# A change to a kernel

A Trainium2 kernel in raw Bass. Each change is traced through the code before it is run; then its result is given, and at the end why.

## The inputs

From the reference program:

~~~python
kernel_name = 'mk_prb_d1_jaxref_r4_38bd3c'
_drawn_inputs = setup_inputs
def setup_inputs(seed: int=0):
    np.random.seed(seed)
    _w = jnp.asarray
    def _L0_attn_setup():
        import jax, jax.numpy as jnp
        import numpy as np
        K_FACTOR = 0.5
        key = jax.random.key(seed)
        k1, k2, k3, k4 = jax.random.split(key, 4)
        B, S, H, I = (1, 512, 1024, 2752)
        x = jax.random.normal(k1, (B, S, H), dtype=jnp.float32)
        w_gate = jax.random.normal(k2, (I, H), dtype=jnp.float32) * 0.02
        w_up = jax.random.normal(k3, (I, H), dtype=jnp.float32) * 0.02
        w_down = jax.random.normal(k4, (H, I), dtype=jnp.float32) * 0.02
        return {'x': x, 'w_gate': w_gate, 'w_up': w_up, 'w_down': w_down}
    _L0_attn_in = _L0_attn_setup()
    def _L0_ffn_setup():
        import jax, jax.numpy as jnp
        import numpy as np
        HID, INT, LAT, NE, K = (1024, 2048, 512, 8, 2)
        LN_EPS = 1e-05
        def _layernorm(x, gamma, beta):
            mu = jnp.mean(x, axis=-1, keepdims=True)
            var = jnp.var(x, axis=-1, keepdims=True)
            return (x - mu) * jax.lax.rsqrt(var + LN_EPS) * gamma + beta
        key = jax.random.key(seed)
        ks = jax.random.split(key, 8)
        s = lambda d: 1.0 / np.sqrt(d)
        return {'hidden_states': jax.random.normal(ks[0], (4, 512, HID), jnp.float32), 'gate_w': jax.random.normal(ks[1], (HID, NE), jnp.float32) * s(HID), 'up_w': jax.random.normal(ks[2], (HID, INT), jnp.float32) * s(HID), 'down_w': jax.random.normal(ks[3], (INT, HID), jnp.float32) * s(INT), 'fc1_w': jax.random.normal(ks[4], (HID, LAT), jnp.float32) * s(HID), 'fc2_w': jax.random.normal(ks[5], (LAT, HID), jnp.float32) * s(LAT), 'expert_w': jax.random.normal(ks[6], (LAT, LAT), jnp.float32), 'ln_gamma': jnp.ones((HID,), jnp.float32), 'ln_beta': jnp.zeros((HID,), jnp.float32)}
    _L0_ffn_in = _L0_ffn_setup()
    _d = {'L0_attn_x': _L0_attn_in['x'], 'L0_attn_w_gate': _L0_attn_in['w_gate'], 'L0_attn_w_up': _L0_attn_in['w_up'], 'L0_attn_w_down': _L0_attn_in['w_down'], 'L0_ffn_gate_w': _L0_ffn_in['gate_w'], 'L0_ffn_up_w': _L0_ffn_in['up_w'], 'L0_ffn_down_w': _L0_ffn_in['down_w'], 'L0_ffn_fc1_w': _L0_ffn_in['fc1_w'], 'L0_ffn_fc2_w': _L0_ffn_in['fc2_w'], 'L0_ffn_expert_w': _L0_ffn_in['expert_w'], 'L0_ffn_ln_gamma': _L0_ffn_in['ln_gamma'], 'L0_ffn_ln_beta': _L0_ffn_in['ln_beta']}
    _x0 = _d['L0_attn_x']
    _d['L0_attn_x'] = jax.random.normal(jax.random.fold_in(jax.random.key(seed), 1), (4, 512, 1024), dtype=_x0.dtype)
    del _x0
    return _d
def setup_inputs(seed=0):
    import zlib
    import numpy as np
    out = dict(_drawn_inputs(seed))
    spreads = {'L0_ffn_ln_gamma': (1.0, 0.2), 'L0_ffn_ln_beta': (0.0, 0.1)}
    factors = {}
    for name, (base, spread) in spreads.items():
        noise = np.random.default_rng([zlib.crc32(name.encode()), seed]).standard_normal(out[name].shape)
        drawn = base * np.exp(spread * noise) if base else spread * noise
        out[name] = jnp.asarray(drawn.astype(out[name].dtype))
    for name, factor in factors.items():
        out[name] = (out[name] * factor).astype(out[name].dtype)
    return out
~~~

## The kernel

This version passes the check below. Parts that the changes do not touch are left out, as marked.

~~~python
from contextlib import ExitStack
import numpy as np
import concourse.bass as bass
from concourse import mybir
F32 = mybir.dt.float32
F32R = mybir.dt.float32r
I32 = mybir.dt.int32
U8 = mybir.dt.uint8
BF16 = mybir.dt.bfloat16
I16 = mybir.dt.int16
ALU = mybir.AluOpType
ACT = mybir.ActivationFunctionType
AX = mybir.AxisListType
P = 128
N = 512
TOKENS, HID = 2048, 1024
GATED, SHARED, LATENT, EXPERTS = 2752, 2048, 512, 8
KEPT = GATED - GATED // 2
EPS = 1e-5
TILES = N // P
BLOCKS = TOKENS // N
HK = HID // P
LK = LATENT // P
GK = -(-GATED // P)
# ... lines 25 to 39 stand in the diff
for _s, (_name, _n) in enumerate(STEPS):
    START[_name], END[_name], SET[_name] = _m, _m + _n - 1, _s % 2
    _m += _n
GRANULES = _m
ENDS = sorted(END.values())
# ... lines 45 to 50 stand in the diff
    FILLED[key] = len(FILLED)
# ... lines 52 to 61 stand in the diff
for _t in range(TILES):
    _fill(("out", 0, _t), _t)
for _t in range(TILES):
    for _h in range(2):
        _fill(("token", _t, _h), 2 * (_t % 2) + _h)
# ... lines 67 to 74 stand in the diff
    bank, use = USE[key]
# ... lines 76 to 102 stand in the diff
            return ctx.enter_context(nc.sbuf_tensor(name, shape, dt))
        def over(name, shape, dt, offset):
            return nc.alloc_sbuf_tensor_at(name, shape, dt, offset=offset)
# ... lines 106 to 128 stand in the diff
        junk_v = sb("junk_v", [P, GK, P], U8)
        junk_s = sb("junk_s", [P, GK, P], BF16)
# ... lines 131 to 140 left out
        top = sb("top", [P, TILES, 8], F32)
# ... lines 142 to 147 left out
        banks = [ctx.enter_context(nc.psum_tensor(f"bank{i}", [P, N], F32)) for i in range(8)]
        raw_loaded = [sem(f"raw_loaded{i}") for i in range(RING)]
# ... lines 150 to 152 left out
        hi_ready = sem("hi_ready")
        lo_ready = sem("lo_ready")
        granule_used = sem("granule_used")
        bank_filled = sem("bank_filled")
        bank_emptied = [sem(f"bank_emptied{i}") for i in range(8)]
        operand_hi = sem("operand_hi")
        hidden_lo = sem("hidden_lo")
        silu_done = sem("silu_done")
        signs_done = sem("signs_done")
        mag_ready = sem("mag_ready")
        route_ready = sem("route_ready")
# ... lines 164 to 169 stand in the diff
        prod_ready = sem("prod_ready")
        norm_step = sem("norm_step")
        std_ready = sem("std_ready")
        apply_step = sem("apply_step")
        tokens_ready = sem("tokens_ready")
        stored = sem("stored")
        def source(m):
# ... lines 177 to 193 stand in the diff
            n = P if k < GK - 1 else LAST
            return w_down[k * P:k * P + n, i * N:(i + 1) * N], n, N
        def rows_of(t):
            return rows[:, t % 2, :]
        block = ctx.enter_context(nc.Block())
        @block.sync
# ... lines 200 to 218 stand in the diff
                    load_granule(m + RING)
# ... lines 220 to 226 stand in the diff
                        if m == TOKENS_LOAD[t]:
                            if t < 2:
                                sp.wait_ge(apply_step, b * 4 * TILES + 4 * (t + 3))
# ... lines 230 to 232 left out
                for t in range(TILES):
                    bank, value = emptied(b, ("out", 1, t))
# ... lines 235 to 240 left out
            sp.wait_ge(stored, 16 * (TILES * BLOCKS + 1))
        @block.gpsimd
        def _(pool):
            pool.memset(ident[:, :], 0.0).then_inc(ident_ready, 1)
# ... lines 245 to 274 stand in the diff
                act.activation(std[:, t:t + 1], var[:, t:t + 1], ACT.Sqrt).then_inc(std_ready, 1)
            def count(b, k, n, t):
# ... lines 277 to 281 left out
            def turn_tokens(t, fills):
                for h in range(2):
                    act.wait_ge(bank_filled, fills[h])
                    half = HK // 2
                    act.activation(tok[0][:, h * half:(h + 1) * half, t * P:(t + 1) * P],
                                   banks[2 * (t % 2) + h][:, :].rearrange("p (k n) -> p k n", n=P),
# ... lines 288 to 297 stand in the diff
                        act.wait_ge(bank_filled, filled(b, (*name, t)))
                        if i < GC - 1:
                            act.activation(mag[:, 4 * i:4 * i + 4, t, :],
                                           banks[bank][:, :].rearrange("p (k n) -> p k n", n=P),
                                           ACT.Silu).then_inc(bank_emptied[bank], 1)
                        else:
# ... lines 304 to 332 stand in the diff
                        if m - n in SEARCH_AT:
                            count(b, SEARCH_AT[m - n], n, t)
                    for t in range(TILES):
                        if m == NORM_AT[t]:
                            standard(TILES + 8 * b + t, t)
                        if m == TOKENS_AT[t]:
# ... lines 339 to 349 stand in the diff
                pe.matmul(out, left[0], right[0], start=first, stop=False)
                pe.matmul(out, left[0], right[1], start=False, stop=False)
                return pe.matmul(out, left[1], right[0], start=False, stop=last)
            def wait_bank(b, key):
                bank, value = emptied(b, key)
                pe.wait_ge(bank_emptied[bank], value - 1)
            def turn_token(t):
                for h in range(2):
                    for k in range(HK // 2):
                        last = pe.transpose(banks[2 * (t % 2) + h][:, k * P:(k + 1) * P],
# ... lines 360 to 370 stand in the diff
                m = START[name] + k
                _, n, width = source(m)
                r = m % RING
                pe.wait_ge(lo_ready, b * GRANULES + m + 1)
# ... lines 375 to 385 stand in the diff
                if kind == "out" and i == 0:
                    bank, value = emptied(b, ("turn", 0, k))
                    pe.wait_ge(bank_emptied[bank], value)
                right = [part[0:n, r, 0:width] for part in w]
                for t in range(TILES):
# ... lines 391 to 394 left out
                    if kind in ("gate", "up"):
                        last = product(out[:, 0:width], [p[:, k, s] for p in tok], right, k == 0, k == count - 1)
# ... lines 397 to 407 stand in the diff
                if k < count - 1:
                    last.then_inc(granule_used, 1)
            for s in bank_emptied:
# ... lines 411 to 429 stand in the diff
                            t = TURN_AFTER.index(k)
                            pe.wait_ge(tokens_ready, TILES * (b + 1) + t + 1)
# ... lines 432 to 435 left out
        def _(dve):
# ... lines 437 to 448 left out
            def normalise(e, t, loads):
                dve.wait_ge(rows_loaded[t % 2], 16 * loads)
                moments(e, t, rows_of(t))
                inverse(e, t)
                dve.tensor_scalar(rows_of(t), rows_of(t), mv[:, t, 0:1], rstd[:, t:t + 1], ALU.subtract,
                                  ALU.mult).then_inc(tokens_ready, 1)
            def turn_tokens(t, highs):
                for h in range(2):
                    half = HK // 2
                    bank = 2 * (t % 2) + h
                    s = slice(t * P, (t + 1) * P)
                    dve.wait_ge(operand_hi, highs + h + 1)
# ... lines 461 to 471 stand in the diff
                        bank, value = emptied(b, ("gate", c, t))
                        dve.wait_ge(bank_emptied[bank], value)
# ... lines 474 to 477 left out
                for i, (ks, ns) in enumerate(parts):
                    dve.tensor_scalar(positive[:, ks, :, ns], mag[:, ks, :, ns], 0.0, 2.0, ALU.is_ge,
                                      ALU.mult).then_inc(signs_done, 1)
                    dve.wait_ge(signs_done, b * (GC + 1) + c + i + 1)
                    bits = mag[:, ks, :, ns].bitcast(I32)
                    dve.tensor_scalar(bits, bits, 0x7FFFFFFF, None, ALU.bitwise_and).then_inc(mag_ready, 1)
# ... lines 484 to 493 stand in the diff
                if kind == "gate":
                    read_gate(b, i)
# ... lines 496 to 509 stand in the diff
                        over_bank, over_value = emptied(b, ("routed" if i < 2 else "shared", i % 2, t))
                        dve.wait_ge(bank_emptied[over_bank], over_value)
                        dve.tensor_tensor(acc[:, t, cols], banks[bank][:, :], acc[:, t, cols],
# ... lines 513 to 543 stand in the diff
                dve.wait_ge(search, at)
                dve.scalar_tensor_tensor(out=step[:, :], in0=cnt[:, :], scalar=float(PAD + 1), in1=cand[:, :],
                                         op0=ALU.is_le, op1=ALU.mult).then_inc(search, 1)
# ... lines 547 to 558 left out
            def drop_ties(b):
# ... lines 560 to 574 left out
                with dve.If(excess > 0):
# ... lines 576 to 591 left out
                    for t in range(TILES):
# ... lines 593 to 598 left out
                                                 op0=ALU.is_le, op1=ALU.mult)
                        dve.drain()
# ... lines 601 to 619 stand in the diff
                    dve.wait_ge(bank_filled, filled(b, ("out", i, t)))
# ... lines 621 to 623 left out
            def apply_norm(b, t):
                at = (b * TILES + t) * 4
# ... lines 626 to 633 left out
                dve.tensor_tensor(acc[:, t, :], acc[:, t, :], rows_of(t), ALU.add).then_inc(apply_step, 1)
            dve.sem_inc(norm_step, 1)
# ... lines 636 to 653 stand in the diff
                            settle(b, SEARCH_AT[m] - 1)
                        search_bit(b, SEARCH_AT[m])
# ... lines 656 to 663 stand in the diff
                                bank, value = emptied(b, ("shared", i, t))
                                dve.wait_ge(bank_emptied[bank], value)
# ... lines 666 to 669 left out
                        if m == TOKENS_AT[t]:
# ... lines 671 to 680 stand in the diff
                    if m == OUT1 + RING:
                        add_out(b, 0)
                add_out(b, 1)
def kernel(**inputs):
    import concourse.bacc as bacc
    from concourse.bass_utils import run_bass_kernel_spmd
# ... lines 687 to 702 stand in the diff
~~~

## The check

Each version is built for the chip and then run in the instruction-level simulator with its race detector on. The run must end, and the outputs must be finite and agree with the reference within bounds. A version can fail by a data race, a semaphore race, a deadlock, NaN or inf, wrong values, a read of memory that it has not written, or a refusal by the build. The simulator fills memory that was never written with NaN and refuses most reads of bytes that still belong to an earlier tile.

## Change 1, to the kernel above

~~~diff
--- before.py
+++ after.py
@@ -25,15 +25,15 @@
 LAST = GATED - (GK - 1) * P
 PAD = P - LAST
 GC = -(-GATED // N)
-GATE_TAIL = GATED - (GC - 1) * N
+TAIL = GATED - (GC - 1) * N
 SC = SHARED // N
 RING = 4
 BITS = 31
 STEPS = [(("gate", c), HK) for c in range(GC)]
-STEPS += [(("latent", 0), HK), (("hidden", 0), HK), (("expert", 0), LK), (("hidden", 1), HK),
+STEPS += [(("latent", 0), HK), (("hidden", 0), HK), (("hidden", 1), HK),
           (("routed", 0), LK), (("routed", 1), LK), (("shared", 0), HK), (("shared", 1), HK),
           (("hidden", 2), HK), (("hidden", 3), HK), (("shared", 2), HK), (("shared", 3), HK)]
-STEPS += [(("up", c), HK) for c in range(GC)]
+STEPS += [(("up", c), HK) for c in range(GC - 1)]
 STEPS += [(("out", 0), GK), (("out", 1), GK)]
 START, END, SET = {}, {}, {}
 _m = 0
@@ -45,6 +45,7 @@
 INNER = GRANULES - len(STEPS)
 TURN_AFTER = [5, 9, 13, 17]
 AHEAD = 4
+TURN_LEAD = 5
 FILLED, USE = {}, {}
 USES = [0] * 8
 def _fill(key, bank):
@@ -52,10 +53,11 @@
     USE[key] = (bank, USES[bank])
     USES[bank] += 1
 for _name, _n in STEPS[:-2]:
+    if _name == ("up", GC - 2):
+        for _c in range(AHEAD):
+            _fill(("turn", 0, _c), _c)
     for _t in range(TILES):
         _fill((*_name, _t), 4 * SET[_name] + _t)
-for _c in range(AHEAD):
-    _fill(("turn", 0, _c), 4 + _c % 4)
 for _k in range(GK):
     if _k + AHEAD < GK:
         _fill(("turn", 0, _k + AHEAD), 4 + (_k + AHEAD) % 4)
@@ -67,8 +69,13 @@
 for _t in range(TILES):
     _fill(("out", 1, _t), 4 + _t)
 FILLS = len(FILLED)
-FIRST_FILLS = 2 * TILES
-FIRST_USES = [2, 2, 2, 2, 0, 0, 0, 0]
+FIRST = [("token", 0), ("token", 1), ("weights", 0), ("token", 2), ("token", 3), ("weights", 1)]
+FIRST_AT, _m = {}, 0
+for _key in FIRST:
+    FIRST_AT[_key] = _m
+    _m += 2 if _key[0] == "token" else LK
+FIRST_FILLS = _m
+FIRST_USES = [2, 2, 2, 2, 2, 2, 2, 2]
 def filled(b, key):
     return FIRST_FILLS + b * FILLS + FILLED[key] + 1
 def emptied(b, key):
@@ -76,27 +83,52 @@
     return bank, 1 + FIRST_USES[bank] + b * USES[bank] + use + 1
 def released(b, m):
     return RING + b * INNER + sum(1 for x in range(m + 1) if x not in ENDS)
+UP0, OUT0, OUT1 = START[("up", 0)], START[("out", 0)], START[("out", 1)]
+HIGH_FROM = {"latent": 0, "hidden": LK, "turn": LK + SC * TILES, "token": LK + SC * TILES + GK}
+HIGHS = LK + SC * TILES + GK + 2 * TILES
+def highs(b, kind, n):
+    return 2 * TILES + b * HIGHS + HIGH_FROM[kind] + n
 READ_AT = {END[name] + RING: name for name, _ in STEPS if name[0] not in ("up", "out")}
-READ_UP_AT = {END[("up", c)] + (RING if c < GC - 1 else 1): ("up", c) for c in range(GC)}
-SEARCH_FROM = END[("gate", GC - 1)] + RING + 1
-UP0, OUT0, OUT1 = START[("up", 0)], START[("out", 0)], START[("out", 1)]
-SEARCH_AT = {SEARCH_FROM: 0}
+READ_UP_AT = {END[("up", c)] + (RING if c < GC - 2 else 1): ("up", c) for c in range(GC - 1)}
+SEARCH_AT = {END[("gate", GC - 1)] + RING + 1: 0}
 while len(SEARCH_AT) < BITS:
-    SEARCH_AT[max(SEARCH_AT) + (4 if max(SEARCH_AT) < UP0 else 3)] = len(SEARCH_AT)
-SEARCH_END = max(SEARCH_AT) + 3
-PRODUCT_AT = {max(SEARCH_END + 6 + g, END[("up", g)] + RING + 1): g for g in range(GC - 1)}
-PRODUCT_AT[OUT0 + 1] = GC - 1
+    _last = max(SEARCH_AT)
+    SEARCH_AT[_last + (3 if _last >= UP0 or len(SEARCH_AT) % 2 else 4)] = len(SEARCH_AT)
+SEARCH_FROM, SEARCH_END = min(SEARCH_AT), max(SEARCH_AT) + 3
+MASK_AT = {SEARCH_END + 1: 0, SEARCH_END + 2: 1, SEARCH_END + 3: 2, SEARCH_END + 4: GC - 1}
+MASK_AT[max(SEARCH_END + 5, END[("up", 3)] + RING + 1)] = 3
+MASK_AT[OUT0 + 2] = 4
+GATED_AT = {OUT0 - TURN_LEAD + c: c for c in range(GK)}
+TURNED_AT = {OUT0 - TURN_LEAD + 3 + c: c for c in range(AHEAD)}
+TURNED_AT.update({OUT0 + c: c for c in range(AHEAD, GK)})
+assert len(GATED_AT) == GK and len(MASK_AT) == GC
+SQUARE_AT = {END[("hidden", i)] + RING + t: (i, t) for i in range(SC) for t in range(TILES)}
+GPSIMD_HI = [m for m in range(SEARCH_FROM, OUT0) if m % 3 == 1]
 NORM_AT = [OUT0 + 2 + 3 * t for t in range(TILES)]
 TOKENS_AT = [OUT0 + 18, OUT0 + 20, OUT1 + 10, OUT1 + 14]
-RESIDUAL_LOAD = [UP0 + 8, UP0 + 9, NORM_AT[0] + 3, NORM_AT[1] + 3]
+RESIDUAL_LOAD = [UP0 + 10, UP0 + 11, NORM_AT[0] + 3, NORM_AT[1] + 3]
 TOKENS_LOAD = [OUT0 + 14, OUT0 + 15, OUT1 + 7, OUT1 + 11]
 VECTOR_TILES = (0, 1)
 SCALAR_TILES = tuple(t for t in range(TILES) if t not in VECTOR_TILES)
 NV, NS = len(VECTOR_TILES), len(SCALAR_TILES)
+def scalar_his(b, m):
+    return b * (GRANULES - len(GPSIMD_HI)) + sum(1 for x in range(m + 1) if x not in GPSIMD_HI)
+def ring_slot_free(eng, raw_loaded, granule_used, bank_filled, b, m):
+    eng.wait_ge(raw_loaded[m % RING], 16 * (b * (GRANULES // RING) + m // RING + 1))
+    before = m - RING
+    if before == -1:
+        eng.wait_ge(bank_filled, FIRST_FILLS + b * FILLS)
+    elif before < 0:
+        eng.wait_ge(granule_used, b * INNER + RING + before + 2)
+    elif before in ENDS:
+        name = next(s for s in END if END[s] == before)
+        eng.wait_ge(bank_filled, filled(b, (*name, TILES - 1)))
+    else:
+        eng.wait_ge(granule_used, released(b, before))
 def searched(k):
     return 1 + k * (3 + NV)
 SEARCHES = searched(BITS) + TILES + 4
-def program(nc, x, w_gate, w_up, w_down, up_w, down_w, fc1_w, expert_w, fc2_w, gamma, beta, y):
+def program(nc, x, w_gate, w_up, w_down, up_w, down_w, fc1_w, expert_w, fc2_w, gamma, beta, routed_w, y):
     ctx = ExitStack()
     with ctx:
         def sb(name, shape, dt):
@@ -106,23 +138,28 @@
         def sem(name):
             return ctx.enter_context(nc.semaphore(name))
         size = GK * TILES * P * 4
-        base = -(-nc.sbuf_base // 32) * 32
-        acc_at, a_at, u_at = base, base + TILES * HID * 4, base + TILES * HID * 4 + size
-        u_size = 4 * HK * N * 4 // 2 + 2 * LK * N * 4
-        sb("regions", [P, (TILES * HID * 4 + size + max(size, u_size)) // 4], F32)
+        acc_at = -(-nc.sbuf_base // 32) * 32
+        a_at = acc_at + TILES * HID * 4
+        u_at = a_at + size
+        rows_at = u_at + size
+        sb("regions", [P, (TILES * HID * 4 + 2 * size + 2 * HID * 4) // 4], F32)
         acc = over("acc", [P, TILES, HID], F32, acc_at)
-        latent = [over(f"latent{i}", [P, LK, N], F32R, acc_at + i * LK * N * 4) for i in range(2)]
+        rows = over("rows", [P, 2, HID], F32, rows_at)
         mag = over("mag", [P, GK, TILES, P], F32, a_at)
         prod = over("prod", [P, GK, TILES, P], F32, u_at)
         prod_t = [over("prod_t0", [P, GK, N], F32R, a_at), over("prod_t1", [P, GK, N], F32R, u_at)]
         hidden = [over(f"hidden{i}", [P, HK, N], F32R, u_at + i * HK * N * 4) for i in range(2)]
-        expert = [over(f"expert{i}", [P, LK, N], F32R, u_at + 2 * HK * N * 4 + i * LK * N * 4) for i in range(2)]
+        squares = over("squares", [P, HK, N], F32, u_at + HK * N * 4)
+        latent = [over("latent0", [P, LK, N], F32R, u_at + 2 * HK * N * 4), over("latent1", [P, LK, N], F32R, rows_at)]
+        assert 2 * HK * N + LK * N <= (GK - 2) * TILES * P
+        expert_raw = over("expert_raw", [P, LK, N], F32, a_at)
+        fc2_raw = over("fc2_raw", [P, LK, HID], F32, a_at + LK * N * 4)
+        expert = [over(f"expert{i}", [P, LK, N], F32R, a_at + (3 + i) * LK * N * 4) for i in range(2)]
+        fc2 = [over(f"fc2_{i}", [P, LK, HID], F32R, u_at + i * LK * HID * 4) for i in range(2)]
         tok = [sb(f"tok{i}", [P, HK, N], F32R) for i in range(2)]
         raw = sb("raw", [P, RING, N], F32)
         w = [sb(f"w{i}", [P, RING, N], F32R) for i in range(2)]
         positive = sb("positive", [P, GK, TILES, P], U8)
-        rows = sb("rows", [P, 2, HID], F32)
-        relu2 = rows[:, :, :].rearrange("p a (b n) -> p (a b) n", n=N)
         gamma_all = sb("gamma_all", [P, HID], F32)
         beta_all = sb("beta_all", [P, HID], F32)
         ident = sb("ident", [P, P], F32)
@@ -164,6 +201,12 @@
         search = sem("search")
         counted = sem("counted")
         squared = sem("squared")
+        gpsimd_hi = sem("gpsimd_hi")
+        gpsimd_turn = sem("gpsimd_turn")
+        first_loaded = sem("first_loaded")
+        first_hi = sem("first_hi")
+        first_lo = sem("first_lo")
+        routed_stored = sem("routed_stored")
         kept = sem("kept")
         masked = sem("masked")
         constants_set = sem("constants_set")
@@ -177,17 +220,15 @@
             name = max((s for s in START if START[s] <= m), key=lambda s: START[s])
             (kind, i), k = name, m - START[name]
             if kind in ("gate", "up"):
-                width = N if i < GC - 1 else GATE_TAIL + (EXPERTS if kind == "gate" else 0)
+                width = N if i < GC - 1 else TAIL + EXPERTS + TAIL
                 src = w_gate if kind == "gate" else w_up
                 return src[k * P:(k + 1) * P, i * N:i * N + width], P, width
             if kind == "latent":
                 return fc1_w[k * P:(k + 1) * P, :], P, N
-            if kind == "expert":
-                return expert_w[k * P:(k + 1) * P, :], P, N
             if kind == "hidden":
                 return up_w[k * P:(k + 1) * P, i * N:(i + 1) * N], P, N
             if kind == "routed":
-                return fc2_w[k * P:(k + 1) * P, i * N:(i + 1) * N], P, N
+                return routed_w[k * P:(k + 1) * P, i * N:(i + 1) * N], P, N
             if kind == "shared":
                 k += HK * (i // 2)
                 return down_w[k * P:(k + 1) * P, i % 2 * N:(i % 2 + 1) * N], P, N
@@ -200,19 +241,26 @@
         def _(sp):
             def load_granule(m):
                 src, n, width = source(m % GRANULES)
+                if m == START[("routed", 0)]:
+                    sp.wait_ge(routed_stored, 16)
                 sp.dma_start(raw[0:n, m % RING, 0:width], src).then_inc(raw_loaded[m % RING], 16)
             def load_rows(b, t):
                 sp.dma_start(rows_of(t), x[bass.ds(((b % BLOCKS) * TILES + t) * P, P), :])\
                   .then_inc(rows_loaded[t % 2], 16)
             for t in range(2):
                 load_rows(0, t)
+            sp.dma_start(expert_raw[:, :, :], expert_w.rearrange("(k p) n -> p k n", p=P)).then_inc(first_loaded, 16)
+            sp.dma_start(fc2_raw[:, :, :], fc2_w.rearrange("(k p) n -> p k n", p=P)).then_inc(first_loaded, 16)
             sp.dma_start(gamma_all[:, :], gamma.to_broadcast([P, HID])).then_inc(consts_loaded, 16)
             sp.dma_start(beta_all[:, :], beta.to_broadcast([P, HID])).then_inc(consts_loaded, 16)
             for m in range(RING):
                 load_granule(m)
             for t in range(2, TILES):
-                sp.wait_ge(bank_filled, 2 * (t - 2) + 2)
+                sp.wait_ge(bank_filled, FIRST_AT[("token", t - 2)] + 2)
                 load_rows(0, t)
+            for t in range(LK):
+                sp.wait_ge(bank_emptied[4 + t], 1 + FIRST_USES[4 + t])
+            sp.dma_start(routed_w.rearrange("(k p) n -> p k n", p=P), acc[:, :, :]).then_inc(routed_stored, 16)
             with sp.Fori(0, BLOCKS) as b:
                 for m in range(GRANULES):
                     sp.wait_ge(lo_ready, b * GRANULES + m + 1)
@@ -220,7 +268,7 @@
                     for t in range(TILES):
                         if m == RESIDUAL_LOAD[t]:
                             if t < 2:
-                                sp.wait_ge(hidden_lo, (b + 1) * SC * TILES + 1)
+                                sp.wait_ge(bank_filled, filled(b, ("routed", 1, TILES - 1)))
                             else:
                                 sp.wait_ge(apply_step, b * 4 * TILES + 4 * (t - 1))
                             load_rows(b, t)
@@ -245,30 +293,45 @@
             pool.wait_ge(ident_ready, 1)
             pool.affine_select(out=ident[:, :], in_=ident[:, :], compare_op=ALU.not_equal, fill=1.0,
                                base=0, pattern=[[-1, P]], channel_multiplier=1).then_inc(ident_ready, 1)
+            for k in range(LK):
+                pool.wait_ge(first_hi, 2 * k + 1)
+                pool.tensor_tensor(expert[1][:, k, :], expert_raw[:, k, :], expert[0][:, k, :],
+                                   ALU.subtract).then_inc(first_lo, 1)
+                pool.wait_ge(first_hi, 2 * k + 2)
+                for h in range(2):
+                    s = slice(h * N, (h + 1) * N)
+                    pool.tensor_tensor(fc2[1][:, k, s], fc2_raw[:, k, s], fc2[0][:, k, s],
+                                       ALU.subtract).then_inc(first_lo, 1)
             with pool.Fori(0, BLOCKS) as b:
                 for m in range(GRANULES):
                     _, n, width = source(m)
                     r = m % RING
-                    pool.wait_ge(hi_ready, b * GRANULES + m + 1)
-                    pool.tensor_tensor(w[1][0:n, r, 0:width], raw[0:n, r, 0:width], w[0][0:n, r, 0:width],
-                                       ALU.subtract).then_inc(lo_ready, 1)
+                    words, hi, lo = (v[0:n, r, 0:width] for v in (raw, *w))
+                    if m in GPSIMD_HI:
+                        ring_slot_free(pool, raw_loaded, granule_used, bank_filled, b, m)
+                        pool.sem_inc(gpsimd_turn, 1)
+                        pool.tensor_scalar(hi, words, 1.0, 1.0, ALU.mult, ALU.mult).then_inc(gpsimd_hi, 1)
+                        pool.wait_ge(gpsimd_hi, b * len(GPSIMD_HI) + GPSIMD_HI.index(m) + 1)
+                    else:
+                        pool.wait_ge(hi_ready, scalar_his(b, m))
+                    pool.tensor_tensor(lo, words, hi, ALU.subtract).then_inc(lo_ready, 1)
+                    if m in SQUARE_AT:
+                        i, t = SQUARE_AT[m]
+                        pool.wait_ge(operand_hi, highs(b, "hidden", i * TILES + t + 1))
+                        n = i % 2 * TILES + t
+                        pool.tensor_tensor(squares[:, n, :], squares[:, n, :], squares[:, n, :],
+                                           ALU.mult).then_inc(squared, 1)
+                    if m in GATED_AT:
+                        c = GATED_AT[m]
+                        pool.wait_ge(masked, (b * GC + c // 4 + 1) * TILES)
+                        pool.tensor_tensor(prod[:, c, :, :], prod[:, c, :, :], mag[:, c, :, :],
+                                           ALU.mult).then_inc(prod_ready, 1)
         @block.scalar
         def _(act):
             def split(b, m):
                 _, n, width = source(m)
                 r = m % RING
-                act.wait_ge(raw_loaded[r], 16 * (b * (GRANULES // RING) + m // RING + 1))
-                before = m - RING
-                if before < 0:
-                    if before == -1:
-                        act.wait_ge(bank_filled, FIRST_FILLS + b * FILLS)
-                    else:
-                        act.wait_ge(granule_used, b * INNER + RING + before + 2)
-                elif before in ENDS:
-                    name = next(s for s in END if END[s] == before)
-                    act.wait_ge(bank_filled, filled(b, (*name, TILES - 1)))
-                else:
-                    act.wait_ge(granule_used, released(b, before))
+                ring_slot_free(act, raw_loaded, granule_used, bank_filled, b, m)
                 act.activation(w[0][0:n, r, 0:width], raw[0:n, r, 0:width], ACT.Copy).then_inc(hi_ready, 1)
             def standard(e, t):
                 act.wait_ge(norm_step, 5 * e + 5)
@@ -288,10 +351,9 @@
                                    ACT.Copy).then_inc(operand_hi, 1)
             def read_step(b, name):
                 kind, i = name
-                if kind == "latent":
+                if kind == "routed" and i == 0:
                     act.wait_ge(stored, 16 * (b * TILES + 1))
-                if kind == "routed" and i == 0:
-                    act.wait_ge(route_ready, b + 1)
+                    act.wait_ge(route_ready, (b + 1) * (TILES + 1))
                 for t in range(TILES):
                     bank = USE[(*name, t)][0]
                     if kind == "gate":
@@ -304,29 +366,49 @@
                             act.activation(mag[:, GK - 2, t, :], banks[bank][:, 0:P], ACT.Silu).then_inc(silu_done, 1)
                             act.activation(mag[:, GK - 1, t, 0:LAST], banks[bank][:, P:P + LAST],
                                            ACT.Silu).then_inc(silu_done, 1)
-                    if kind in ("latent", "expert"):
+                    if kind == "latent":
                         act.wait_ge(bank_filled, filled(b, (*name, t)))
-                        to = latent if kind == "latent" else expert
-                        act.activation(to[0][:, t, :], banks[bank][:, :], ACT.Copy).then_inc(operand_hi, 1)
+                        act.activation(latent[0][:, t, :], banks[bank][:, :], ACT.Copy).then_inc(operand_hi, 1)
                     if kind == "hidden":
-                        if t == 0:
-                            act.wait_ge(hidden_lo, b * SC * TILES + i * TILES + 1)
+                        n = i % 2 * TILES + t
                         act.wait_ge(bank_filled, filled(b, (*name, t)))
-                        act.activation(relu2[:, t, :], banks[bank][:, :], ACT.Relu).then_inc(bank_emptied[bank], 1)
+                        act.activation(squares[:, n, :], banks[bank][:, :], ACT.Relu).then_inc(bank_emptied[bank], 1)
                         act.wait_ge(bank_emptied[bank], emptied(b, (*name, t))[1])
-                        act.activation(hidden[0][:, i % 2 * TILES + t, :], relu2[:, t, :],
+                        act.activation(hidden[0][:, n, :], squares[:, n, :],
                                        ACT.Square).then_inc(operand_hi, 1)
                     if kind == "routed":
                         act.wait_ge(bank_filled, filled(b, (*name, t)))
                         act.activation(acc[:, t, i * N:(i + 1) * N], banks[bank][:, :], ACT.Copy,
                                        scale=route[:, t:t + 1]).then_inc(bank_emptied[bank], 1)
             act.sem_inc(stored, 16)
-            for t in range(TILES):
-                standard(t, t)
-                turn_tokens(t, [2 * t + 1, 2 * t + 2])
+            def first_parts(k):
+                act.wait_ge(first_loaded, 32)
+                act.activation(expert[0][:, k, :], expert_raw[:, k, :], ACT.Copy).then_inc(first_hi, 1)
+                act.activation(fc2[0][:, k, :], fc2_raw[:, k, :], ACT.Copy).then_inc(first_hi, 1)
+            def first_copy(h):
+                for t in range(LK):
+                    act.wait_ge(bank_filled, FIRST_AT[("weights", h)] + t + 1)
+                    act.activation(acc[:, t, h * N:(h + 1) * N], banks[4 + t][:, :], ACT.Copy).then_inc(bank_emptied[4 + t], 1)
+            def first_tokens(t):
+                turn_tokens(t, [FIRST_AT[("token", t)] + 1, FIRST_AT[("token", t)] + 2])
+            standard(0, 0)
+            first_parts(0)
+            first_parts(1)
+            standard(1, 1)
+            first_tokens(0)
+            first_parts(2)
+            first_parts(3)
+            first_tokens(1)
+            standard(2, 2)
+            standard(3, 3)
+            first_copy(0)
+            first_tokens(2)
+            first_tokens(3)
+            first_copy(1)
             with act.Fori(0, BLOCKS) as b:
                 for m in range(GRANULES):
-                    split(b, m)
+                    if m not in GPSIMD_HI:
+                        split(b, m)
                     if m in READ_AT:
                         read_step(b, READ_AT[m])
                     for n, t in enumerate(SCALAR_TILES):
@@ -339,11 +421,11 @@
                             standard(TILES + 8 * b + TILES + t, t)
                         if m == OUT1 + TURN_AFTER[t] + RING:
                             turn_tokens(t, [filled(b, ("token", t, h)) for h in range(2)])
-                    if OUT0 <= m < OUT0 + GK:
-                        c = m - OUT0
+                    if m in TURNED_AT:
+                        c = TURNED_AT[m]
                         n = P if c < GK - 1 else LAST
                         act.wait_ge(bank_filled, filled(b, ("turn", 0, c)))
-                        act.activation(prod_t[0][0:n, c, :], banks[4 + c % 4][0:n, :], ACT.Copy).then_inc(operand_hi, 1)
+                        act.activation(prod_t[0][0:n, c, :], banks[USE[("turn", 0, c)][0]][0:n, :], ACT.Copy).then_inc(operand_hi, 1)
         @block.tensor
         def _(pe):
             def product(out, left, right, first, last):
@@ -360,11 +442,11 @@
                                             rows_of(t)[:, (h * HK // 2 + k) * P:(h * HK // 2 + k + 1) * P], ident[:, :])
                     last.then_inc(bank_filled, 1)
             def turn_product(b, c):
+                bank = USE[("turn", 0, c)][0]
                 wait_bank(b, ("turn", 0, c))
-                if c % 4 == 0:
-                    pe.wait_ge(prod_ready, b * GC + c // 4 + 1)
-                for t in range(TILES):
-                    last = pe.transpose(banks[4 + c % 4][:, t * P:(t + 1) * P], prod[:, c, t, :], ident[:, :])
+                pe.wait_ge(prod_ready, b * GK + c + 1)
+                for t in range(TILES):
+                    last = pe.transpose(banks[bank][:, t * P:(t + 1) * P], prod[:, c, t, :], ident[:, :])
                 last.then_inc(bank_filled, 1)
             def granule(b, name, k, count):
                 kind, i = name
@@ -375,11 +457,8 @@
                 if kind == "gate" and i == 0 and k == 0:
                     for t in range(TILES):
                         pe.wait_ge(bank_emptied[t], 1 + FIRST_USES[t] + b * USES[t])
-                if kind == "expert":
+                if kind == "routed" and i == 0:
                     bank, value = emptied(b, ("latent", 0, k))
-                    pe.wait_ge(bank_emptied[bank], value)
-                if kind == "routed":
-                    bank, value = emptied(b, ("expert", 0, k))
                     pe.wait_ge(bank_emptied[bank], value)
                 if kind == "shared":
                     pe.wait_ge(hidden_lo, b * SC * TILES + HK * (i // 2) + k + 2)
@@ -397,11 +476,8 @@
                     elif kind in ("latent", "hidden"):
                         last = product(out[:, :], [p[:, r, s] for p in w], [p[:, k, :] for p in tok],
                                        k == 0, k == count - 1)
-                    elif kind == "expert":
-                        last = product(out[:, :], [p[:, r, s] for p in w], [p[:, k, :] for p in latent],
-                                       k == 0, k == count - 1)
                     else:
-                        left = {"routed": expert, "shared": hidden, "out": prod_t}[kind]
+                        left = {"routed": latent, "shared": hidden, "out": prod_t}[kind]
                         last = product(out[:, :], [p[0:n, k, s] for p in left], right, k == 0, k == count - 1)
                     if k == count - 1:
                         last.then_inc(bank_filled, 1)
@@ -411,19 +487,29 @@
                 pe.sem_inc(s, 1)
             pe.sem_inc(granule_used, RING)
             pe.wait_ge(ident_ready, 2)
-            for t in range(TILES):
-                pe.wait_ge(tokens_ready, t + 1)
-                if t >= 2:
-                    for h in range(2):
-                        pe.wait_ge(bank_emptied[2 * (t % 2) + h], 2)
-                turn_token(t)
+            for kind, i in FIRST:
+                if kind == "token":
+                    pe.wait_ge(tokens_ready, i + 1)
+                    if i >= 2:
+                        for h in range(2):
+                            pe.wait_ge(bank_emptied[2 * (i % 2) + h], 2)
+                    turn_token(i)
+                else:
+                    for k in range(LK):
+                        pe.wait_ge(first_lo, 3 * k + 2 + i)
+                        for t in range(LK):
+                            if k == 0 and i:
+                                pe.wait_ge(bank_emptied[4 + t], 2)
+                            last = product(banks[4 + t][:, :], [p[:, k, t * P:(t + 1) * P] for p in expert],
+                                           [p[:, k, i * N:(i + 1) * N] for p in fc2], k == 0, k == LK - 1)
+                            if k == LK - 1:
+                                last.then_inc(bank_filled, 1)
             with pe.Fori(0, BLOCKS) as b:
                 for name, count in STEPS:
-                    if name == ("out", 0):
-                        for c in range(AHEAD):
-                            turn_product(b, c)
                     for k in range(count):
                         granule(b, name, k, count)
+                        if 0 <= START[name] + k - (OUT0 - TURN_LEAD) < AHEAD:
+                            turn_product(b, START[name] + k - (OUT0 - TURN_LEAD))
                         if name == ("out", 0) and k + AHEAD < GK:
                             turn_product(b, k + AHEAD)
                         if name == ("out", 1) and k in TURN_AFTER:
@@ -461,11 +547,6 @@
                     dve.tensor_tensor(tok[1][:, h * half:(h + 1) * half, s],
                                       banks[bank][:, :].rearrange("p (k n) -> p k n", n=P),
                                       tok[0][:, h * half:(h + 1) * half, s], ALU.subtract).then_inc(bank_emptied[bank], 1)
-            HIGHS = 2 * LK + SC * TILES + GK + 2 * TILES
-            def highs(b, kind, n):
-                first = {"latent": 0, "hidden0": LK, "expert": LK + TILES, "hidden": 2 * LK + TILES,
-                         "turn": 2 * LK + SC * TILES, "token": 2 * LK + SC * TILES + GK}[kind]
-                return 2 * TILES + b * HIGHS + first + n
             def read_gate(b, c):
                 if c < GC - 1:
                     for t in range(TILES):
@@ -484,10 +565,8 @@
             def read_logits(b):
                 for t in range(TILES):
                     bank = USE[("gate", GC - 1, t)][0]
-                    dve.max(top[:, t, :], banks[bank][:, GATE_TAIL:GATE_TAIL + EXPERTS]).then_inc(bank_emptied[bank], 1)
-                for t in range(TILES):
-                    bank, value = emptied(b, ("gate", GC - 1, t))
-                    dve.wait_ge(bank_emptied[bank], value)
+                    dve.max(top[:, t, :], banks[bank][:, TAIL:TAIL + EXPERTS]).then_inc(route_ready, 1)
+                dve.wait_ge(route_ready, b * (TILES + 1) + TILES)
                 dve.tensor_tensor(route[:, :], top[:, :, 0], top[:, :, 1], ALU.add).then_inc(route_ready, 1)
             def read_step(b, name):
                 kind, i = name
@@ -496,14 +575,22 @@
                     if i == GC - 1:
                         read_logits(b)
                         dve.memset(mag[:, GK - 1, :, LAST:P], -1.0).then_inc(mag_ready, 1)
+                        dve.memset(prod[:, GK - 1, :, LAST:P], 0.0).then_inc(mag_ready, 1)
+                        for t in range(TILES):
+                            bank = USE[("gate", GC - 1, t)][0]
+                            for ks, ns, first in ((GK - 2, slice(0, P), TAIL + EXPERTS),
+                                                  (GK - 1, slice(0, LAST), TAIL + EXPERTS + P)):
+                                ins = dve.scalar_tensor_tensor(
+                                    out=prod[:, ks, t, ns], in0=positive[:, ks, t, ns], scalar=-1.0,
+                                    in1=banks[bank][:, first:first + ns.stop], op0=ALU.add, op1=ALU.mult)
+                                ins.then_inc(bank_emptied[bank] if ks == GK - 1 else kept, 1)
                 for t in range(TILES):
                     key = (*name, t)
                     bank, value = USE[key][0], emptied(b, key)[1]
                     cols = slice(i % 2 * N, (i % 2 + 1) * N)
-                    if kind in ("latent", "expert"):
-                        to = latent if kind == "latent" else expert
+                    if kind == "latent":
                         dve.wait_ge(operand_hi, highs(b, kind, t + 1))
-                        dve.tensor_tensor(to[1][:, t, :], banks[bank][:, :], to[0][:, t, :],
+                        dve.tensor_tensor(latent[1][:, t, :], banks[bank][:, :], latent[0][:, t, :],
                                           ALU.subtract).then_inc(bank_emptied[bank], 1)
                     if kind == "shared":
                         dve.wait_ge(bank_filled, filled(b, key))
@@ -513,31 +600,10 @@
                                           ALU.add).then_inc(bank_emptied[bank], 1)
                     if kind == "up":
                         dve.wait_ge(bank_filled, filled(b, key))
-                        if i < GC - 1:
-                            dve.scalar_tensor_tensor(out=prod[:, 4 * i:4 * i + 4, t, :],
-                                                     in0=positive[:, 4 * i:4 * i + 4, t, :], scalar=-1.0,
-                                                     in1=banks[bank][:, :].rearrange("p (k n) -> p k n", n=P),
-                                                     op0=ALU.add, op1=ALU.mult).then_inc(bank_emptied[bank], 1)
-                        else:
-                            dve.scalar_tensor_tensor(out=prod[:, GK - 2, t, :], in0=positive[:, GK - 2, t, :],
-                                                     scalar=-1.0, in1=banks[bank][:, 0:P],
-                                                     op0=ALU.add, op1=ALU.mult).then_inc(kept, 1)
-                            dve.scalar_tensor_tensor(out=prod[:, GK - 1, t, 0:LAST],
-                                                     in0=positive[:, GK - 1, t, 0:LAST], scalar=-1.0,
-                                                     in1=banks[bank][:, P:P + LAST],
-                                                     op0=ALU.add, op1=ALU.mult).then_inc(bank_emptied[bank], 1)
-                if kind == "up" and i == GC - 1:
-                    dve.memset(prod[:, GK - 1, :, LAST:P], 0.0).then_inc(kept, 1)
-                if kind == "hidden":
-                    for t in range(TILES):
-                        n = i % 2 * TILES + t
-                        dve.wait_ge(operand_hi, highs(b, "hidden0" if i == 0 else "hidden",
-                                                      t + 1 if i == 0 else (i - 1) * TILES + t + 1))
-                        dve.tensor_tensor(relu2[:, t, :], relu2[:, t, :], relu2[:, t, :], ALU.mult).then_inc(squared, 1)
-                        dve.wait_ge(squared, b * SC * TILES + i * TILES + t + 1)
-                        dve.tensor_tensor(hidden[1][:, n, :], relu2[:, t, :], hidden[0][:, n, :],
-                                          ALU.subtract).then_inc(hidden_lo, 1)
-            KEPT_STEPS = TILES + 1
+                        dve.scalar_tensor_tensor(out=prod[:, 4 * i:4 * i + 4, t, :],
+                                                 in0=positive[:, 4 * i:4 * i + 4, t, :], scalar=-1.0,
+                                                 in1=banks[bank][:, :].rearrange("p (k n) -> p k n", n=P),
+                                                 op0=ALU.add, op1=ALU.mult).then_inc(bank_emptied[bank], 1)
             def settle(b, k):
                 at = b * SEARCHES + searched(k) + 1 + NV
                 dve.wait_ge(counted, (b * BITS + k + 1) * NS)
@@ -601,19 +667,16 @@
                         dve.scalar_tensor_tensor(out=mag[:, :, t, :], in0=junk_v[:, :, :], scalar=neg[:, t:t + 1],
                                                  in1=mag[:, :, t, :], op0=ALU.mult, op1=ALU.add)
                     dve.drain()
-            def gated_product(b, g):
+            def mask(b, g):
                 ks = slice(4 * g, min(4 * g + 4, GK))
-                at = b * KEPT_STEPS
-                for t in range(TILES):
-                    bank, value = emptied(b, ("up", g, t))
+                for t in range(TILES):
+                    bank, value = emptied(b, ("up", g, t) if g < GC - 1 else ("gate", g, t))
                     dve.wait_ge(bank_emptied[bank], value)
                     if g == GC - 1:
-                        dve.wait_ge(kept, at + TILES + 1)
+                        dve.wait_ge(kept, (b + 1) * TILES)
                     dve.scalar_tensor_tensor(out=prod[:, ks, t, :], in0=mag[:, ks, t, :], scalar=thr[:, t:t + 1],
                                              in1=prod[:, ks, t, :], op0=ALU.is_ge, op1=ALU.mult)\
                        .then_inc(masked, 1)
-                dve.wait_ge(masked, (b * GC + g + 1) * TILES)
-                dve.tensor_tensor(prod[:, ks, :, :], prod[:, ks, :, :], mag[:, ks, :, :], ALU.mult).then_inc(prod_ready, 1)
             def add_out(b, i):
                 for t in range(TILES):
                     bank = USE[("out", i, t)][0]
@@ -636,18 +699,26 @@
             dve.sem_inc(hidden_lo, 1)
             dve.memset(most[:, :], 0.0).then_inc(constants_set, 1)
             dve.wait_ge(constants_set, 1)
-            for t in range(TILES):
+            normalise(0, 0, 1)
+            for t in range(1, TILES):
                 normalise(t, t, t // 2 + 1)
-                turn_tokens(t, 2 * t)
+                turn_tokens(t - 1, 2 * (t - 1))
+            turn_tokens(TILES - 1, 2 * (TILES - 1))
             dve.wait_ge(consts_loaded, 32)
             with dve.Fori(0, BLOCKS) as b:
                 for m in range(GRANULES):
-                    if m in READ_AT:
+                    if m in READ_AT and READ_AT[m][0] != "hidden":
                         read_step(b, READ_AT[m])
+                    if m - 1 in SQUARE_AT:
+                        i, t = SQUARE_AT[m - 1]
+                        n = i % 2 * TILES + t
+                        dve.wait_ge(squared, b * SC * TILES + i * TILES + t + 1)
+                        dve.tensor_tensor(hidden[1][:, n, :], squares[:, n, :], hidden[0][:, n, :],
+                                          ALU.subtract).then_inc(hidden_lo, 1)
                     if m in READ_UP_AT:
                         read_step(b, READ_UP_AT[m])
                     if m == SEARCH_FROM:
-                        dve.wait_ge(mag_ready, (b + 1) * (GC + 2))
+                        dve.wait_ge(mag_ready, (b + 1) * (GC + 3))
                         dve.memset(thr[:, :], 0.0).then_inc(search, 1)
                     if m in SEARCH_AT:
                         if SEARCH_AT[m]:
@@ -656,8 +727,8 @@
                     if m == SEARCH_END:
                         settle(b, BITS - 1)
                         drop_ties(b)
-                    if m in PRODUCT_AT:
-                        gated_product(b, PRODUCT_AT[m])
+                    if m in MASK_AT:
+                        mask(b, MASK_AT[m])
                     for t in range(TILES):
                         if m == NORM_AT[t]:
                             for i in (2, 3):
@@ -671,10 +742,10 @@
                             normalise(TILES + 8 * b + TILES + t, t, 2 + 4 * b + 2 + t // 2 + 1)
                         if m == OUT1 + TURN_AFTER[t] + RING:
                             turn_tokens(t, highs(b, "token", 2 * t))
-                    if OUT0 <= m < OUT0 + GK:
-                        c = m - OUT0
+                    if m in TURNED_AT:
+                        c = TURNED_AT[m]
                         n = P if c < GK - 1 else LAST
-                        bank = 4 + c % 4
+                        bank = USE[("turn", 0, c)][0]
                         dve.wait_ge(operand_hi, highs(b, "turn", c + 1))
                         dve.tensor_tensor(prod_t[1][0:n, c, :], banks[bank][0:n, :], prod_t[0][0:n, c, :],
                                           ALU.subtract).then_inc(bank_emptied[bank], 1)
@@ -687,16 +758,18 @@
     a = {k: np.asarray(v) for k, v in inputs.items()}
     arrays = {
         "x": np.ascontiguousarray(a["L0_attn_x"].reshape(TOKENS, HID)),
-        "w_gate": np.ascontiguousarray(np.concatenate([a["L0_attn_w_gate"].T, a["L0_ffn_gate_w"]], axis=1)),
-        "w_up": np.ascontiguousarray(a["L0_attn_w_up"].T),
+        "w_gate": np.ascontiguousarray(np.concatenate(
+            [a["L0_attn_w_gate"].T, a["L0_ffn_gate_w"], a["L0_attn_w_up"][GATED - TAIL:].T], axis=1)),
+        "w_up": np.ascontiguousarray(a["L0_attn_w_up"][:GATED - TAIL].T),
         "w_down": np.ascontiguousarray(a["L0_attn_w_down"].T),
         "up_w": a["L0_ffn_up_w"], "down_w": a["L0_ffn_down_w"], "fc1_w": a["L0_ffn_fc1_w"],
-        "expert_w": a["L0_ffn_expert_w"], "fc2_w": a["L0_ffn_fc2_w"],
+        "expert_w": a["L0_ffn_expert_w"].T, "fc2_w": a["L0_ffn_fc2_w"],
         "gamma": a["L0_ffn_ln_gamma"].reshape(1, HID), "beta": a["L0_ffn_ln_beta"].reshape(1, HID),
     }
     nc = bacc.Bacc("TRN2", target_bir_lowering=False, num_devices=1)
     args = [nc.dram_tensor(f"{k}_dram", v.shape, F32, kind="ExternalInput").ap() for k, v in arrays.items()]
     y = nc.dram_tensor("y_dram", (TOKENS, HID), F32, kind="ExternalOutput").ap()
-    program(nc, *args, y)
+    routed_w = nc.dram_tensor("routed_w", (LATENT, HID), F32, kind="Internal").ap()
+    program(nc, *args, routed_w, y)
     r = run_bass_kernel_spmd(nc, [{f"{k}_dram": np.ascontiguousarray(v) for k, v in arrays.items()}], core_ids=[0])
     return r.results[0]["y_dram"].reshape(a["L0_attn_x"].shape)
~~~

### Trace

1. Diff, in order.
- Constants and `STEPS`: "expert" dropped, `("up", 5)` folded into `("gate", 5)`; turns 0..3 filled before `("up", 4)`, banks 0..3.
- `FIRST`, `FIRST_USES`: prologue fills; `highs` moved to module level.
- Schedules `SEARCH_AT`, `MASK_AT`, `GATED_AT`, `TURNED_AT`, `SQUARE_AT`, `GPSIMD_HI`; helpers `scalar_his`, `ring_slot_free`.
- Buffers: `rows`, `squares`, `latent`, `expert`, `fc2` and raws overlaid on "regions"; new semaphores and DRAM `routed_w`.
- Sync: new loads, the store of `acc`, guard on routed granules, residual guard.
- Pool: weight lows, some highs, squares, gated products.
- Scalar, PE, Vector: matching reads, prologue, masks. Host: transposed `expert_w`, regrouped columns.

2. Granule numbers. GK=22, GC=6, TAIL=192, LAST=64. gate is 0..47, latent 48..55, hidden0 56..63, hidden1 64..71, routed 72..79, shared0/1 80..95, hidden2/3 96..111, shared2/3 112..127, up0..4 128..167, out0 168..189, out1 190..211. GRANULES=212, divisible by RING, and INNER=188. Search starts at 52, reaches 129 after 22 steps and 153 after 30; SEARCH_END=156. `MASK_AT` is 157:0, 158:1, 159:2, 160:5, 164:3, 170:4.

3. Overlays. `size`=22*2048=45056. In U: hidden0 0..16384, hidden1 and `squares` 16384..32768, latent0 32768..40960; chunks 20 and 21 of `prod` start at 40960, so the assert holds with equality. latent1 needs 8192 B and rows has 8192. In A: raws end at 24576, expert parts at 40960. fc2 parts end at 32768 in U. Regions take 114688 against 110592 plus separate rows 8192 before: 4096 B less. The space shrinks.

4. Prologue waits. Fills are token0 0, token1 2, weights0 4, token2 8, token3 10, weights1 12, total 16. Banks 4..7 are filled twice, matching `FIRST_USES`. Vector does `normalise(1)`, turn 0, `normalise(2)`, turn 1, and so on; scalar does `standard(1)` before `first_tokens(0)`, and `standard(2)` after `first_tokens(1)`, whose fills 3 and 4 need only tokens_ready 2. PE token2 needs bank_emptied 2 from turn 0, done before `normalise(3)`. Weights0 waits `3*k+2`: the expert low and half 0; weights1 waits `3*k+3`. No cycle appears.

5. Is the folded weight right? The left operand is expert transposed on the host, [k, m], so `lhsT.T @ rhs` gives expert @ fc2. `acc[:, t, :]` holds rows t*128+p and is stored with "(k p) n". Sync waits for 1+2=3 on each of banks 4..7, the second copy. The routed0 load waits `routed_stored`; the first routed write to `acc` needs a PE fill fed by that load, so the DMA has finished reading `acc`. Closed by `sp.wait_ge(routed_stored, 16)`.

6. Gate 5. Width is 392, columns 2560..2952 of 2752+8+192. Chunk 20 reads bank columns 200..328, chunk 21 reads 328..392. `positive` is complete by the waited `signs_done`. `kept` gets 4 per block and the wait is `(b+1)*TILES`. mag_ready is 7+2=9=GC+3. The pad is zeroed in `prod`. route_ready is 5 per block in both waits. The bank is released once, by the chunk 21 instruction. `top` maxima precede that release.

7. Ring with two high writers. `scalar_his` counts granules outside `GPSIMD_HI`; pool waits on its own `gpsimd_hi` before the subtract. Slot reuse for before=-4 waits b*188+4-2, exactly granule 208 of the last block. PE waits lo_ready, which follows either high. Raw is reloaded only after lo_ready. The pool operands are all in SBUF, which it can access.

8. Squares. hidden0 is read at 67; pool squares at 67..70 after `highs(b,"hidden",t+1)`, which is after scalar's Square read. Vector subtracts at 68..71 after `squared`. Can hidden2's Relu at 107 overwrite parts still in use? It waits for fills of hidden2, after PE shared1, which waited hidden_lo. shared2 k=7 at granule 119 needs hidden_lo 17, given by vector at 119; that needs pool 118 and scalar 115, none needing granule 119. Closed without a cycle.

9. Mask count. Pool waits `(b*GC + c//4 + 1)*TILES`, yet masks run 0,1,2,5,3,4. For c=12 the wait is 16, met by masks 0,1,2,5 before mask 3. Can pool read group 3 unmasked? c=12 runs at pool 175, after the high of 175, which needs granule 171 used. PE granule 168 already needs banks 0..3 emptied of turns 0..3, and turn 3 is emptied by vector at 169, after mask 3 at 164 in a strict FIFO queue per the Trainium skill's PSUM page. For c=16 at 179, the wait 20 does not cover mask 4 at 170; granule 175 (out0 k=7) waits for turn 7, emptied at vector 175. c=20 waits for all 24. Order holds through the data chain, though the count alone does not give it.

10. Turns. PE turns 0..3 follow granules 163..166 and need prod_ready c+1, from pool 163+c, whose lows come first. Banks 0..3 were emptied of up3 at vector 163. Scalar and vector read them at 166..169; up4's fill comes at 167 and is read at 168, before turn 2. Granule 168 needs turn 3 emptied: vector 169, scalar 169 needs only granule 165 and turn 3's fill, which follows granule 166. Turn 4 needs up4 emptied and pool 167. Turn 21 follows granule 185, pool 184. Scalar overwrites mag[c] as `prod_t[0]` only after pool has read it, through prod_ready and the fill.

11. operand_hi order is latent 4, hidden 16, turn 22, token 8: scalar issues them at 59, 67..115, 166..189 and from 199. HIGHS=50 agrees.

12. rows. latent1 is written at vector 59, after PE has transposed all tokens. Residual loads at 138 and 139 wait for the routed1 fill, the last read of latent1. Act's wait on `stored` now stands before routed0's write to `acc`, the first write to it in a block.

13. up0's write to `prod` at 139 waits the up0 fill, after shared3 has read hidden. Chunks 20 and 21, written at 51, are past latent0's end and past the previous block's out1 reads in PE order.

14. Weighing: the riskiest new access is pool's gated product of chunk 12 against mask 3. It is closed by `pe.wait_ge(bank_emptied[bank], value)` for the turns, followed by `granule_used`. No fault was met; the forecast is that the version passes, with the residual risk in that indirect order.

Verdict before the run: it passes the check (chance of passing: 80 in 100).

### Result

The version passed the check.

## Why change 1 passed

A near version failed with a data race:

~~~text
RaceCondition: Single-core race (core 0)
WRITE(acc_49) without proper synchronization with prior op READ(latent0_50) which is PE instruction #1042, but this WRITE is only synchronized with PE instructions through #1031.
Prior Instruction I-5889 :  PE Matmult out=[dt.float32@bank0_set:[[512, 128], [1, 512]]] in=[dt.float32r@w1_set:[[2048, 128], [1, 512]], dt.float32r@latent0_50_set:[[2048, 128], [1, 128]]] start_tensor_calc=False stop_tensor_calc=False tile_size=(128, 128) tile_position=(0, 0) 
[cut]
~~~

From that version to this one (the hunks that bear on the fault; 5 others are left out):

~~~diff
--- before.py
+++ after.py
@@ -142,11 +142,15 @@
         a_at = acc_at + TILES * HID * 4
         u_at = a_at + size
-        sb("regions", [P, (TILES * HID * 4 + 2 * size) // 4], F32)
+        rows_at = u_at + size
+        sb("regions", [P, (TILES * HID * 4 + 2 * size + 2 * HID * 4) // 4], F32)
         acc = over("acc", [P, TILES, HID], F32, acc_at)
-        latent = [over(f"latent{i}", [P, LK, N], F32R, acc_at + i * LK * N * 4) for i in range(2)]
+        rows = over("rows", [P, 2, HID], F32, rows_at)
         mag = over("mag", [P, GK, TILES, P], F32, a_at)
         prod = over("prod", [P, GK, TILES, P], F32, u_at)
         prod_t = [over("prod_t0", [P, GK, N], F32R, a_at), over("prod_t1", [P, GK, N], F32R, u_at)]
         hidden = [over(f"hidden{i}", [P, HK, N], F32R, u_at + i * HK * N * 4) for i in range(2)]
+        squares = over("squares", [P, HK, N], F32, u_at + HK * N * 4)
+        latent = [over("latent0", [P, LK, N], F32R, u_at + 2 * HK * N * 4), over("latent1", [P, LK, N], F32R, rows_at)]
+        assert 2 * HK * N + LK * N <= (GK - 2) * TILES * P
         expert_raw = over("expert_raw", [P, LK, N], F32, a_at)
         fc2_raw = over("fc2_raw", [P, LK, HID], F32, a_at + LK * N * 4)
@@ -267,5 +269,5 @@
                         if m == RESIDUAL_LOAD[t]:
                             if t < 2:
-                                sp.wait_ge(hidden_lo, (b + 1) * SC * TILES + 1)
+                                sp.wait_ge(bank_filled, filled(b, ("routed", 1, TILES - 1)))
                             else:
                                 sp.wait_ge(apply_step, b * 4 * TILES + 4 * (t - 1))
~~~

The easiest break was the lifetime of `latent`. With the expert step folded away, `"routed": latent` makes both routed steps read it: routed0 in granules 72..75 and routed1 in 76..79. Scalar handles routed0 at granule 79 and writes `acc[:, t, i * N:(i + 1) * N]`, and the latest PE work it waits for is routed0's fill (its waits on `stored` and `route_ready` concern earlier work). Nothing orders that write after routed1's matmuls.

The near version placed both latent parts at `acc_at + i * LK * N * 4`, inside `acc`. Its message names WRITE(acc_49) against a PE READ(latent0_50). The matmul goes to bank0. Routed0 is in set 1 and routed1 in set 0, so it is most likely routed1's. The write was synchronized only through PE #1031, before #1042.

This version puts `latent0` at `u_at + 2 * HK * N * 4`, bytes 32768..40960 of U, and `latent1` at `rows_at`, so the early write to `acc` touches neither. The residual load into `rows` now waits for `filled(b, ("routed", 1, TILES - 1))`, the last read of `latent1`.

The original kernel also kept latent in `acc`. There the expert step consumed it, and routed read `expert` in U.

The deciding rule comes from the message: a write and another engine's access to the same bytes need an ordering. That this layout has one is supported by the code and the simulator pass.

The trace in hindsight. The forecast was right. Steps 3 and 12 carry it: step 3 gives the disjoint layout, and step 12 covers reuse of `rows` and the moved `stored` wait. The trace never set routed0's write to `acc` at 79 against routed1's latent reads in 76..79, so the main risk was closed by layout, not argued. Step 14 chose the mask order instead. Steps 9 and 10 say granule 168 needs turn 3 emptied; the printed wait for `emptied(b, ("turn", 0, k))` gives only turn 0 there, and the rest relies on left-out lines. The printed wait at granule 171 covers turn 3 and still closes chunk 12 at pool 175. The pass settles those doubts for the simulator; a chip was not run.

To carry over. When a removed step makes a later one read an older overlaid buffer, recompute that buffer's last read and compare it with every write to the bytes it shares, including result writes from the first of several steps that read it.
